# A change to a kernel

A Trainium2 kernel in raw Bass. Each change is traced through the code before it is run; then its result is given, and at the end why.

## The inputs

From the reference program:

~~~python
kernel_name = 'mk_vit_tower_cls_d4_tok_img1024_r4_820176'
~~~

The reference program's inputs, by name, type and shape:

~~~text
x: float32 [32, 3, 128, 128]
cls_tok: float32 [1, 1, 256]
L0_tok_W: float32 [256, 768]
L0_tok_b: float32 [256]
L0_attn_w_qkv: float32 [3072, 256]
L0_attn_w_proj: float32 [256, 1024]
L0_attn_b_proj: float32 [256]
L0_ffn_w1: float32 [256, 1024]
L0_ffn_b1: float32 [1024]
L0_ffn_w2: float32 [1024, 256]
L0_ffn_b2: float32 [256]
L1_attn_ln_gamma: float32 [256]
L1_attn_ln_beta: float32 [256]
L1_attn_w_qkv: float32 [3072, 256]
L1_attn_w_out: float32 [256, 1024]
L1_attn_b_out: float32 [256]
L1_ffn_Wg: float32 [256, 8]
L1_ffn_W1: float32 [8, 256, 512]
L1_ffn_W2: float32 [8, 256, 512]
L1_ffn_W3: float32 [8, 512, 256]
L2_attn_w_disp: float32 [256, 256]
L2_attn_b_disp: float32 [256]
L2_attn_w_val: float32 [256, 256]
L2_attn_b_val: float32 [256]
L2_attn_rel_pos_emb: float32 [32, 16]
L2_attn_w_state: float32 [16, 16]
L2_attn_b_state: float32 [16]
L2_attn_w_strain: float32 [16, 16]
L2_attn_b_strain: float32 [16]
L2_attn_w_state_i: float32 [16, 16]
L2_attn_w_state_j: float32 [16, 16]
L2_attn_w_pos: float32 [16, 16]
L2_attn_w_bond_out: float32 [16, 1]
L2_attn_b_bond_out: float32 [1]
L2_attn_w_damage: float32 [16, 16]
L2_attn_b_damage: float32 [16]
L2_attn_w_damage_out: float32 [16, 1]
L2_attn_b_damage_out: float32 [1]
L2_attn_w_cproj: float32 [256, 256]
L2_attn_b_cproj: float32 [256]
L2_ffn_wg: float32 [256, 16]
L2_ffn_bg: float32 [16]
L2_ffn_w1: float32 [16, 256, 64]
L2_ffn_b1: float32 [16, 64]
L2_ffn_w2: float32 [16, 64, 256]
L2_ffn_b2: float32 [16, 256]
L2_ffn_gamma: float32 [256]
L2_ffn_beta: float32 [256]
L3_attn_W_attn: float32 [256, 768]
L3_attn_b_attn: float32 [768]
L3_attn_W_proj: float32 [256, 256]
L3_attn_b_proj: float32 [256]
L3_ffn_Wg: float32 [256, 8]
L3_ffn_bg: float32 [8]
L3_ffn_W1: float32 [8, 256, 256]
L3_ffn_b1: float32 [8, 256]
L3_ffn_W2: float32 [8, 256, 256]
L3_ffn_b2: float32 [8, 256]
~~~

## The kernel

This version passes the check below. Parts that the changes do not touch are left out, as marked.

~~~python
import concourse.bass as bass
from concourse import mybir
from contextlib import ExitStack
f32 = mybir.dt.float32
bf16 = mybir.dt.bfloat16
ACT = mybir.ActivationFunctionType
ALU = mybir.AluOpType
AX = mybir.AxisListType
B, NPATCH, S, D = 32, 64, 65, 256
T = B * S
KC = D // 128
GS = 4
GT = GS * S
NG = B // GS
FT = 416
NF = T // FT
HEADS = 16
DH = 64
INNER = HEADS * DH
DH3 = D // HEADS
LAGS = 32
LN_EPS = 1e-5
NEG = -1e30
STEP = 2.0 ** -12
CLIP = 8.0 - STEP
HALF = STEP / 2 - 2.0 ** -22
MAGIC = 1.5 * 2.0 ** 23 * STEP
QK8 = 8.0
FMAGIC = 1.5 * 2.0 ** 15
SMAGIC = 1.5 * 2.0 ** 21
SFLOOR = 31.5 / 256
class Ctx:
    pass
def flat(ap):
    return ap.rearrange("p a b -> p (a b)")
def steps(nc, k, st, n):
    g = st.enter_context(nc.Fori(0, n))
    st.callback(nc.all_engine_barrier, sems_to_clear=k.step_sems)
    return g, st.enter_context(nc.Block())
def layernorm(nc, k, src, dst, affine=None):
    sums, variance = k.ps[0:2], k.ps[2:4]
    k.norms += 1
    with ExitStack() as st:
        def sb(name, shape):
            return st.enter_context(nc.sbuf_tensor(f"{name}_{k.norms}", shape, f32))
        XC = sb("ln_centred", [128, 2, KC, FT])
        SQ = sb("ln_squares", [128, 2, KC, FT])
        SD = sb("ln_std", [128, 2, FT])
        RS = sb("ln_rstd", [128, 2, FT])
        block = st.enter_context(nc.Block())
        cols = [slice(t * FT, (t + 1) * FT) for t in range(NF)]
        @block.tensor
        def _(pe):
            for t in range(NF + 1):
                if t < NF:
                    if t >= 2:
                        pe.wait_ge(k.centred, t - 1)
                    for c in range(KC):
                        mm = nc.tensor.matmul(sums[t % 2][:, 0:FT], k.MEAN[:, :], src[:, c, cols[t]],
                                              start=(c == 0), stop=(c == KC - 1))
                    mm.then_inc(k.summed, 1)
                if t >= 1:
                    pe.wait_ge(k.squared, t)
                    if t >= 3:
                        pe.wait_ge(k.rooted, t - 2)
                    for c in range(KC):
                        mm = nc.tensor.matmul(variance[(t - 1) % 2][:, 0:FT], k.MEAN[:, :],
                                              SQ[:, (t - 1) % 2, c, :], start=(c == 0), stop=(c == KC - 1))
                    mm.then_inc(k.varied, 1)
        @block.scalar
        def _(act):
            for t in range(NF + 1):
                if t < NF:
                    act.wait_ge(k.centred, t + 1)
                    if t >= 2:
                        act.wait_ge(k.varied, t - 1)
                    nc.scalar.activation(SQ[:, t % 2], XC[:, t % 2], ACT.Square).then_inc(k.squared, 1)
                if t >= 1:
                    act.wait_ge(k.varied, t)
                    if t >= 3:
                        act.wait_ge(k.inverted, t - 2)
                    nc.scalar.activation(SD[:, (t - 1) % 2], variance[(t - 1) % 2][:, 0:FT], ACT.Sqrt,
                                         bias=k.EPS[:, 0:1]).then_inc(k.rooted, 1)
            if affine:
                for t in range(NF):
                    act.wait_ge(k.normed, t + 1)
                    for c in range(KC):
                        nc.scalar.activation(dst[:, c, cols[t]], dst[:, c, cols[t]], ACT.Identity,
                                             scale=affine[:, c:c + 1],
                                             bias=affine[:, KC + c:KC + c + 1]).then_inc(k.shifted, 1)
        @block.vector
        def _(dve):
            for t in range(NF + 1):
                if t < NF:
                    dve.wait_ge(k.summed, t + 1)
                    if t >= 2:
                        dve.wait_ge(k.squared, t - 1)
                        dve.wait_ge(k.normed, t - 1)
                    nc.vector.tensor_tensor(XC[:, t % 2], src[:, :, cols[t]],
                                            sums[t % 2][:, 0:FT].unsqueeze(1).to_broadcast([128, KC, FT]),
                                            ALU.subtract).then_inc(k.centred, 1)
                if t >= 1:
                    u = t - 1
                    dve.wait_ge(k.rooted, u + 1)
                    if u >= 2:
                        dve.wait_ge(k.normed, u - 1)
                    nc.vector.reciprocal(RS[:, u % 2], SD[:, u % 2]).then_inc(k.inverted, 1)
                    dve.wait_ge(k.inverted, u + 1)
                    dve.wait_ge(k.centred, u + 1)
                    nc.vector.tensor_tensor(dst[:, :, cols[u]], XC[:, u % 2],
                                            RS[:, u % 2].unsqueeze(1).to_broadcast([128, KC, FT]),
                                            ALU.mult).then_inc(k.normed, 1)
    nc.all_engine_barrier(sems_to_clear=k.step_sems)
def tokens(nc, k):
    with ExitStack() as st:
        P = st.enter_context(nc.sbuf_tensor("patches", [128, 6, B * NPATCH], f32))
        WT = st.enter_context(nc.sbuf_tensor("tok_w", [128, 6, D], f32))
        block = st.enter_context(nc.Block())
        G = GS * NPATCH
        Hs = k.H[:, :, :].rearrange("p k (b s) -> p k b s", s=S)
        @block.sync
        def _(sp):
            sp.dma_start(WT[:, :, :], k.d["tok_W"].rearrange("j p n -> p j n")).then_inc(k.tok_w, 16)
            sp.dma_start(k.TOKB[:, :], k.d["tok_b"]).then_inc(k.tok_w, 16)
            sp.dma_start(k.CLS[:, :], k.d["cls"]).then_inc(k.tok_w, 16)
            for g in range(NG):
                sp.dma_start(P[:, :, g * G:(g + 1) * G],
                             k.d["patches"][:, :, g * G:(g + 1) * G].rearrange("j p n -> p j n")).then_inc(k.patch[g], 16)
            for dst, src in k.small_loads:
                sp.dma_start(dst, src).then_inc(k.small, 16)
            k.load_attn(sp, 0)
            sp.wait_ge(k.small, 16 * len(k.small_loads))
        @block.gpsimd
        def _(pool):
            nc.gpsimd.memset(k.MEAN[:, :], 1.0 / D).then_inc(k.consts, 1)
            nc.gpsimd.memset(k.ONES[:, :], 1.0).then_inc(k.consts, 1)
            nc.gpsimd.memset(k.EPS[:, 0:1], LN_EPS).then_inc(k.consts, 1)
            nc.gpsimd.memset(k.EPS[:, 1:2], 0.25).then_inc(k.consts, 1)
            nc.gpsimd.memset(k.ZEROS[:, :], 0.0).then_inc(k.consts, 1)
        @block.tensor
        def _(pe):
            pe.wait_ge(k.tok_w, 48)
            for g in range(NG):
                pe.wait_ge(k.patch[g], 16)
                for m in range(KC):
                    n = g * KC + m
                    if n >= 4:
                        pe.wait_ge(k.evicted, n - 3)
                    for j in range(6):
                        mm = nc.tensor.matmul(k.ps[n % 4][:, 0:G], WT[:, j, m * 128:(m + 1) * 128],
                                              P[:, j, g * G:(g + 1) * G], start=(j == 0), stop=(j == 5))
                    mm.then_inc(k.filled, 1)
        @block.scalar
        def _(act):
            act.wait_ge(k.tok_w, 48)
            for g in range(NG):
                for m in range(KC):
                    n = g * KC + m
                    act.wait_ge(k.filled, n + 1)
                    nc.scalar.activation(Hs[:, m, g * GS:(g + 1) * GS, 1:S],
                                         k.ps[n % 4][:, 0:G].rearrange("p (b s) -> p b s", s=NPATCH),
                                         ACT.Identity, bias=k.TOKB[:, m:m + 1]).then_inc(k.evicted, 1)
        @block.vector
        def _(dve):
            dve.wait_ge(k.tok_w, 48)
            for m in range(KC):
                nc.vector.tensor_copy(Hs[:, m, :, 0], k.CLS[:, m:m + 1].to_broadcast([128, B])).then_inc(k.centred, 1)
    nc.all_engine_barrier(sems_to_clear=k.step_sems)
HALF_TILES = 8 + GS
SLOT_TILES = [range(0, 3), range(3, 6), range(6, 8), range(8, 10), range(10, 12), range(12, 14), range(14, 16),
              range(16, 18), range(18, 20), range(20, 22), range(22, 24)]
NU = 2 * GS
def qkv_tile(t):
    half, r = 1 - t // HALF_TILES, t % HALF_TILES
    if r < 8:
        return half, (r // 4) * 8 + 4 * half + r % 4, None
    return half, None, r - 8
def qkv_product(nc, k, bank, x, t):
    half, m, s = qkv_tile(t)
    for c in range(KC):
        if s is None:
            mm = nc.tensor.matmul(bank[:, 0:GT], k.WQKV[:, c, m * 128:(m + 1) * 128], x[:, c, :],
                                  start=(c == 0), stop=(c == KC - 1))
        else:
            a = 2 * INNER + half * 512
            mm = nc.tensor.matmul(bank[0:S, :], x[:, c, s * S:(s + 1) * S], k.WQKV[:, c, a:a + 512],
                                  start=(c == 0), stop=(c == KC - 1))
    return mm
def qkv_place(QK, V, t):
    half, m, s = qkv_tile(t)
    if s is None:
        return QK[:, m, :], 128, GT
    return V[:, s, half * 512:half * 512 + 512], S, 512
def attention_fixed_point(nc, k):
    W = 2 * GT
    wsem, wcount = k.attn_loaded[0]
    with ExitStack() as st:
        def sb(name, shape, dt=f32):
            return st.enter_context(nc.sbuf_tensor(name, shape, dt))
        X = [sb("a0_x", [128, KC, GT]), sb("a0_x_next", [128, KC, GT])]
        QK = sb("a0_qk", [128, 16, GT])
        V = sb("a0_v", [S, GS, INNER])
        OT = sb("a0_out", [128, 8, GT])
        C = sb("a0_clipped", [128, 4, 512])
        SG = sb("a0_sign", [128, 4, 512], bf16)
        SC = sb("a0_scores", [S, 2, W])
        SS = sb("a0_score_sign", [S, 2, W], bf16)
        E = sb("a0_exp", [S, 2, W])
        LD = sb("a0_log_den", [S, W])
        RD = sb("a0_rden", [S, 2, W])
        PR = sb("a0_probs", [S, 2, W])
        CO = sb("a0_out_clipped", [128, GT])
        SO = sb("a0_out_sign", [128, GT], bf16)
        Z = sb("a0_proj", [128, KC, GT])
        lin, PV = k.ps[0:3], k.ps[3]
        Sc = [k.PS[:, 4:6], k.PS[:, 6:8]]
        def product(pe, i, t):
            if i >= 3:
                pe.wait_ge(k.clipped, i - 2)
            qkv_product(nc, k, lin[i % 3], X[t // HALF_TILES], t).then_inc(k.filled, 1)
        def sign(act, i, t):
            _, n, w = qkv_place(QK, V, t)
            act.wait_ge(k.clipped, i + 1)
            if i >= 4:
                act.wait_ge(k.moved, i - 3)
            nc.scalar.activation(SG[0:n, i % 4, 0:w], C[0:n, i % 4, 0:w], ACT.Sign).then_inc(k.signed, 1)
        def clip(dve, i, t):
            _, n, w = qkv_place(QK, V, t)
            dve.wait_ge(k.filled, i + 1)
            if i >= 4:
                dve.wait_ge(k.rounded, i - 3)
            nc.vector.tensor_scalar(C[0:n, i % 4, 0:w], lin[i % 3][0:n, 0:w], CLIP, -CLIP, ALU.min,
                                    ALU.max).then_inc(k.clipped, 1)
        def move(dve, i, t):
            _, n, w = qkv_place(QK, V, t)
            dve.wait_ge(k.signed, i + 1)
            nc.vector.scalar_tensor_tensor(C[0:n, i % 4, 0:w], SG[0:n, i % 4, 0:w], -HALF, C[0:n, i % 4, 0:w],
                                           ALU.mult, ALU.add).then_inc(k.moved, 1)
        def rounds(dve, i, t):
            dst, n, w = qkv_place(QK, V, t)
            dve.wait_ge(k.moved, i + 1)
            nc.vector.tensor_scalar(dst, C[0:n, i % 4, 0:w], MAGIC, -MAGIC, ALU.add, ALU.add).then_inc(k.rounded, 1)
        def truncate(dve, i, tiles, last):
            clip(dve, i, tiles[i])
            if i >= 1:
                move(dve, i - 1, tiles[i - 1])
            if i >= 2:
                rounds(dve, i - 2, tiles[i - 2])
            if last:
                if i >= 1:
                    rounds(dve, i - 1, tiles[i - 1])
                move(dve, i, tiles[i])
                rounds(dve, i, tiles[i])
        with nc.Block() as block:
            tiles = range(HALF_TILES, 2 * HALF_TILES)
            @block.gpsimd
            def _(pool):
                nc.gpsimd.tensor_copy(X[1][:, :, :], k.XN[:, :, 0:GT]).then_inc(k.xg, 1)
            @block.tensor
            def _(pe):
                pe.wait_ge(wsem, wcount)
                pe.wait_ge(k.xg, 1)
                for i, t in enumerate(tiles):
                    product(pe, i, t)
            @block.scalar
            def _(act):
                for i, t in enumerate(tiles):
                    sign(act, i, t)
            @block.vector
            def _(dve):
                for i in range(len(tiles)):
                    truncate(dve, i, tiles, i == len(tiles) - 1)
        nc.all_engine_barrier(sems_to_clear=k.step_sems)
        def step(g, block, more):
            Hg = k.H[:, :, bass.ds(g * GT, GT)]
            slots = SLOT_TILES if more else SLOT_TILES[:5] + [range(0)] * 6
            NT = 2 * HALF_TILES if more else HALF_TILES
            @block.gpsimd
            def _(pool):
                nc.gpsimd.tensor_copy(X[0][:, :, :], k.XN[:, :, bass.ds(g * GT, GT)]).then_inc(k.xg, 1)
                if more:
                    nc.gpsimd.tensor_copy(X[1][:, :, :], k.XN[:, :, bass.ds((g + 1) * GT, GT)]).then_inc(k.xg, 1)
            @block.tensor
            def _(pe):
                def qkv(tiles):
                    for t in tiles:
                        if t in (0, HALF_TILES):
                            pe.wait_ge(k.xg, 1 + t // HALF_TILES)
                        product(pe, t, t)
                for u in range(NU + 3):
                    todo = list(slots[u])
                    if u < NU:
                        h, s = u // GS, u % GS
                        if u == GS:
                            pe.wait_ge(k.rounded, 8)
                        if u >= 2:
                            pe.wait_ge(k.logged, u - 1)
                        for j in range(4):
                            for r in range(2):
                                mm = nc.tensor.matmul(Sc[u % 2][0:S, r, j * S:(j + 1) * S],
                                                      QK[r * 64:r * 64 + 64, 8 + 4 * h + j, s * S:(s + 1) * S],
                                                      QK[r * 64:r * 64 + 64, 4 * h + j, s * S:(s + 1) * S],
                                                      start=True, stop=True)
                        mm.then_inc(k.scored, 1)
                    qkv(todo[:1])
                    if 1 <= u <= NU:
                        v = u - 1
                        pe.wait_ge(k.exped, v + 1)
                        for r in range(2):
                            mm = nc.tensor.matmul(Sc[v % 2][0:S, r, 0:GT], k.ONES[0:S, 0:S],
                                                  E[:, v % 2, r * GT:(r + 1) * GT], start=True, stop=True)
                        mm.then_inc(k.summed, 1)
                    qkv(todo[1:2])
                    if 2 <= u <= NU + 1:
                        v = u - 2
                        h, s = v // GS, v % GS
                        pe.wait_ge(k.probs, v + 1)
                        if v == GS:
                            pe.wait_ge(k.rounded, HALF_TILES)
                        if v >= 1:
                            pe.wait_ge(k.out_clipped, v)
                        for j in range(4):
                            for r in range(2):
                                head = 8 * h + 2 * j + r
                                mm = nc.tensor.matmul(PV[r * 64:r * 64 + 64, j * S:(j + 1) * S],
                                                      V[:, s, head * DH:(head + 1) * DH],
                                                      PR[:, v % 2, r * GT + j * S:r * GT + (j + 1) * S],
                                                      start=True, stop=True)
                        mm.then_inc(k.weighted, 1)
                    qkv(todo[2:])
                pe.wait_ge(k.clipped, NT)
                pe.wait_ge(k.out_done, NU)
                for m in range(KC):
                    for j in range(8):
                        mm = nc.tensor.matmul(lin[m][:, 0:GT], k.WPROJ[:, j, m * 128:(m + 1) * 128], OT[:, j, :],
                                              start=(j == 0), stop=(j == 7))
                    mm.then_inc(k.projected, 1)
            @block.scalar
            def _(act):
                for u in range(NU + 3):
                    todo = list(slots[u])
                    if u < NU:
                        act.wait_ge(k.score_clipped, u + 1)
                        if u >= 2:
                            act.wait_ge(k.score_moved, u - 1)
                        nc.scalar.activation(SS[:, u % 2], SC[:, u % 2], ACT.Sign).then_inc(k.score_signed, 1)
                    if u >= 3:
                        v = u - 3
                        act.wait_ge(k.out_clipped, v + 1)
                        if v >= 1:
                            act.wait_ge(k.out_moved, v)
                        nc.scalar.activation(SO[:, :], CO[:, :], ACT.Sign).then_inc(k.out_signed, 1)
                    for t in todo[:1]:
                        sign(act, t, t)
                    if 1 <= u <= NU:
                        v = u - 1
                        act.wait_ge(k.summed, v + 1)
                        if v >= 1:
                            act.wait_ge(k.inverted, v)
                        nc.scalar.activation(LD[:, :].rearrange("p (r c) -> p r c", r=2), Sc[v % 2][0:S, :, 0:GT],
                                             ACT.Ln).then_inc(k.logged, 1)
                    if u < NU:
                        act.wait_ge(k.score_done, u + 1)
                        if u >= 2:
                            act.wait_ge(k.multiplied, u - 1)
                            act.wait_ge(k.summed, u - 1)
                        nc.scalar.activation(E[:, u % 2], SC[:, u % 2], ACT.Exp, scale=1.0 / QK8).then_inc(k.exped, 1)
                    if 1 <= u <= NU:
                        act.wait_ge(k.logged, v + 1)
                        if v >= 2:
                            act.wait_ge(k.multiplied, v - 1)
# ... lines 372 to 381 left out
                def qkv(tiles):
                    for t in tiles:
                        if t == HALF_TILES:
                            dve.wait_ge(k.scored, GS)
                        if t == 2 * HALF_TILES - GS + 2:
                            dve.wait_ge(k.weighted, GS)
                        truncate(dve, t, range(NT), t == NT - 1)
# ... lines 389 to 455 left out
def ffn_piecewise(nc, k):
    NH = 8
    wsem, wcount = k.ffn0_loaded
    with ExitStack() as st:
        def sb(name, shape):
            return st.enter_context(nc.sbuf_tensor(name, shape, f32))
        SH = sb("f0_shifted", [128, 2, FT])
        XQ = sb("f0_rounded", [128, 2, FT])
        XS = sb("f0_left", [128, 2, FT])
        Y0 = sb("f0_y0", [128, 2, FT])
        Y1 = sb("f0_y1", [128, 2, FT])
        DY = sb("f0_dy", [128, 2, FT])
        HID = sb("f0_hidden", [128, NH, FT])
        OQ = sb("f0_out", [128, KC, FT])
# ... lines 470 to 489 left out
        def _(act):
            for m in range(NH):
                act.wait_ge(k.floored, m + 1)
                if m >= 2:
                    act.wait_ge(k.added, m - 1)
                    act.wait_ge(k.subtracted, m - 1)
                nc.scalar.activation(Y0[:, m % 2], XS[:, m % 2], ACT.Gelu).then_inc(k.gelu0, 1)
                nc.scalar.activation(Y1[:, m % 2], XS[:, m % 2], ACT.Gelu, bias=k.EPS[:, 1:2]).then_inc(k.gelu1, 1)
        @block.gpsimd
        def _(pool):
            for m in range(NH):
                pool.wait_ge(k.gelu0, m + 1)
                pool.wait_ge(k.gelu1, m + 1)
                if m >= 2:
                    pool.wait_ge(k.multiplied, m - 1)
                nc.gpsimd.tensor_tensor(DY[:, m % 2], Y1[:, m % 2], Y0[:, m % 2], ALU.subtract).then_inc(k.subtracted, 1)
# ... lines 506 to 521 left out
            def interpolate(m):
                dve.wait_ge(k.subtracted, m + 1)
                dve.wait_ge(k.offset, m + 1)
                nc.vector.scalar_tensor_tensor(DY[:, m % 2], XQ[:, m % 2], 4.0, DY[:, m % 2], ALU.mult,
                                               ALU.mult).then_inc(k.multiplied, 1)
                dve.wait_ge(k.multiplied, m + 1)
                nc.vector.tensor_tensor(DY[:, m % 2], DY[:, m % 2], Y0[:, m % 2], ALU.add).then_inc(k.added, 1)
                dve.wait_ge(k.added, m + 1)
                nc.vector.tensor_scalar(HID[:, m, :], DY[:, m % 2], FMAGIC, -FMAGIC, ALU.add, ALU.add).then_inc(k.rounded, 1)
# ... lines 531 to 542 left out
def attention_softmax(nc, k):
    NV, NQK = 2 * GS, 2 * INNER // 128
    NLIN = NV + NQK
    NU = 2 * GS
    W = 2 * GT
    wsem, wcount = k.attn_loaded[1]
    with ExitStack() as st:
        def sb(name, shape, dt=f32):
            return st.enter_context(nc.sbuf_tensor(name, shape, dt))
        XG = sb("a1_x", [128, KC, GT])
        QK = sb("a1_qk", [128, NQK, GT])
        V = sb("a1_v", [S, GS, INNER])
        OT = sb("a1_out", [128, 8, GT])
        SM = sb("a1_probs", [S, 2, W])
        PT = sb("a1_probs_t", [S, 2, W])
        MX = sb("a1_max", [S, 2, 8])
        SUM = sb("a1_sum", [S, 2, 8])
# ... lines 560 to 564 left out
        def _(pool):
            nc.gpsimd.tensor_copy(XG[:, :, :], k.XN[:, :, bass.ds(g * GT, GT)]).then_inc(k.xg, 1)
# ... lines 567 to 681 left out
def gates(nc, k, kind, E, WG, bias, store):
    NCH = B * E // 128
    SLOTS = S // 2
    k.gates += 1
    with ExitStack() as st:
        def sb(name, shape):
            return st.enter_context(nc.sbuf_tensor(f"{name}_{k.gates}", shape, f32))
        L = sb("logits", [S, B, E])
        KEY = sb("gate_key", [S, B, E])
# ... lines 691 to 694 left out
        KM = sb("gate_keymax", [S, B])
        DEN = sb("gate_denominator", [S, E])
        WT = sb("gate_transposed", [128, NCH, S])
        if kind == "slots":
            GE = sb("slot_ge", [128, S, S])
            TRI = sb("slot_earlier", [128, S, S])
            ROW = sb("slot_row", [128, S])
            COL = sb("slot_column", [128, S])
        block = st.enter_context(nc.Block())
        def per_expert(m):
            return m.unsqueeze(2).to_broadcast([S, B, E])
        @block.tensor
        def _(pe):
            pe.wait_ge(k.gate_w, 16 * k.gate_loads)
            for b in range(B):
                for c in range(KC):
                    mm = nc.tensor.matmul(k.ps[0][0:S, b * E:(b + 1) * E], k.XN[:, c, b * S:(b + 1) * S], WG[:, c, :],
                                          start=(c == 0), stop=(c == KC - 1))
            mm.then_inc(k.filled, 1)
            pe.wait_ge(k.routed, 1)
            for j in range(NCH):
                mm = nc.tensor.transpose(k.ps[1][:, j * S:(j + 1) * S], flat(L[:, :, :])[:, j * 128:(j + 1) * 128],
                                         k.IDENT[0:S, 0:S])
            mm.then_inc(k.transposed, 1)
        @block.scalar
        def _(act):
            act.wait_ge(k.centred, 1)
            if kind == "top2":
                nc.scalar.activation(M2[:, :], M2[:, :], ACT.Exp).then_inc(k.exped, 1)
            else:
                nc.scalar.activation(L[:, :, :], L[:, :, :], ACT.Exp).then_inc(k.exped, 1)
# ... lines 726 to 728 left out
            def link(ins):
                chain[0] += 1
                ins.then_inc(k.moved, 1)
                dve.wait_ge(k.moved, chain[0])
            def first_max(onehot, v, m):
                link(nc.vector.reduce_max(m, v, AX.X))
                link(nc.vector.tensor_tensor(KEY[:, :, :], v, per_expert(m), ALU.is_equal))
                link(nc.vector.tensor_tensor(KEY[:, :, :], KEY[:, :, :],
                                             k.RANKS[:, 0:E].unsqueeze(1).to_broadcast([S, B, E]), ALU.mult))
                link(nc.vector.reduce_max(KM[:, :], KEY[:, :, :], AX.X))
                link(nc.vector.tensor_tensor(onehot, KEY[:, :, :], per_expert(KM[:, :]), ALU.is_equal))
# ... lines 740 to 799 left out
        def _(sp):
            if kind == "slots":
                sp.dma_start(flat(TRI[:, :, :]), k.d["tri"].to_broadcast([128, S * S])).then_inc(k.arrived0, 16)
            sp.wait_ge(k.gated, 1)
            for j in range(NCH):
                sp.dma_start(store.rearrange("b e s -> (b e) s")[j * 128:(j + 1) * 128, :], WT[:, j, :]).then_inc(k.stored, 16)
            k.stores += 16 * NCH
            sp.wait_ge(k.stored, k.stores)
    nc.all_engine_barrier(sems_to_clear=k.step_sems)
def experts(nc, k, kind, E, store, weights, WIDTH, NF1):
    PAIR = kind == "swiglu"
    TY_SLOTS = 2
    k.mixtures += 1
    with ExitStack() as st:
        def sb(name, shape):
            return st.enter_context(nc.sbuf_tensor(f"{name}_{k.mixtures}", shape, f32))
        GR = sb("gate_rows", [128, 2, T])
        SU = sb("expert_act", [128, 2, FT])
        HID = sb("expert_hidden", [128, 2, NF1, FT])
        TY = sb("expert_out", [128, TY_SLOTS, FT])
        W = [k.WB[:, x * WIDTH:(x + 1) * WIDTH] for x in range(2)]
        def load(sp, x, e, sem):
            sp.dma_start(W[x], weights[bass.ds(e, 1)].rearrange("a p n -> p (a n)")).then_inc(sem, 16)
            sp.dma_start(GR[:, x, :].rearrange("p (a b s) -> p a b s", a=1, s=S),
                         store[:, bass.ds(e, 1), :].rearrange("b a s -> a b s").unsqueeze(0)
                         .to_broadcast([128, 1, B, S])).then_inc(sem, 16)
        with nc.Block() as first:
            @first.sync
            def _(sp):
                load(sp, 0, 0, k.first_expert)
                k.first_loads += 32
                sp.wait_ge(k.first_expert, k.first_loads)
        i, block = steps(nc, k, st, E // 2)
        @block.sync
        def _(sp):
            load(sp, 1, 2 * i + 1, k.loaded)
            sp.wait_ge(k.projected, NF)
            sp.wait_ge(k.gated, KC * NF)
            load(sp, 0, (2 * i + 2) % E, k.prefetched)
            sp.wait_ge(k.prefetched, 32)
# ... lines 840 to 923 left out
def windows(nc, k, skewed):
    R = GS * KC
    PAD = S + LAGS - 1
    SLOTS = 8
    LAG = [16 * half + 4 * q + i for half in range(2) for i in range(4) for q in range(4)]
    with ExitStack() as st:
        def sb(name, shape, dt=f32):
            return st.enter_context(nc.sbuf_tensor(name, shape, dt))
        XG = sb("w_x", [128, KC, GT])
        DP = sb("w_disp", [128, R, PAD])
        WSUM = sb("w_sums", [128, 2, R, PAD])
        MD = sb("w_mean_diff", [128, R, S])
        ST = sb("w_state", [128, R, S])
        AS, BS, AD, BD = (sb(f"w_{n}", [128, R, S]) for n in ("as", "bs", "ad", "bd"))
        U = sb("w_inner", [128, SLOTS, 2, R, S])
        SIG = sb("w_sigmoid", [128, GT])
        LG = sb("w_logits", [128, 2, KC, GT])
        WS = sb("w_weights", [S, GS, LAGS, HEADS])
        MX = sb("w_max", [S, GS, HEADS])
        SUM = sb("w_sum", [S, GS, HEADS])
        g, block = steps(nc, k, st, NG)
        P = k.A2W
        DISP, STRAIN, NSTRAIN, WJ, WI, WDAM, STATE = P["disp"], P["strain"], P["nstrain"], P["wj"], P["wi"], P["wdam"], P["state"]
        def rows(ap, m):
            return ap[:, m * GS:(m + 1) * GS, :]
        def cols(bank):
            return bank[:, 0:GT].rearrange("p (b s) -> p b s", s=S)
        @block.gpsimd
        def _(pool):
            nc.gpsimd.tensor_copy(XG[:, :, :], k.XN[:, :, bass.ds(g * GT, GT)]).then_inc(k.xg, 1)
            nc.gpsimd.memset(DP[:, :, 0:LAGS - 1], 0.0).then_inc(k.padded, 1)
        @block.tensor
        def _(pe):
            def zeros(half, first):
                for bank in range(4 * half, 4 * half + 4):
                    mm = nc.tensor.matmul(k.ps[bank][:, 0:GT], k.ZEROB[:, 0:128], k.ZEROB[:, 0:GT],
                                          start=first, stop=not first)
                return mm
# ... lines 962 to 1072 left out
            def by_head(s):
                return WS[:, s].rearrange("p j c -> p c j")
# ... lines 1075 to 1096 left out
        def _(sp):
            sp.wait_ge(k.zeroed, 16 * B)
            for s in range(GS):
                sp.wait_ge(k.probs, s + 1)
                sp.dma_start(skewed[bass.ds(g * GS + s, 1)].rearrange("a (t c) -> t (a c)", c=(PAD + 1) * HEADS)[:, 0:LAGS * HEADS],
                             WS[:, s].rearrange("p j c -> p (j c)")).then_inc(k.loaded, 16)
            sp.wait_ge(k.loaded, 16 * GS)
def windows_out(nc, k, skewed):
    PAD = S + LAGS - 1
    NB = 4 * GS
    with ExitStack() as st:
        def sb(name, shape, dt=f32):
            return st.enter_context(nc.sbuf_tensor(name, shape, dt))
        XG = sb("wo_x", [128, KC, GT])
        V = sb("wo_v", [S, GS, D])
        WD = sb("wo_weights", [S, GS, S * HEADS])
        PT = sb("wo_weights_t", [S, 2, GT])
        ON = sb("wo_out", [S, 2, D])
        OT = sb("wo_out_t", [128, KC, GT])
# ... lines 1116 to 1118 left out
        def _(sp):
            for s in range(GS):
                sp.dma_start(WD[:, s, :],
                             skewed[bass.ds(g * GS + s, 1), 0:S * PAD * HEADS]
                             .rearrange("a (t c) -> t (a c)", c=PAD * HEADS)[:, (LAGS - 1) * HEADS:]).then_inc(k.arrived[s], 16)
            for s in range(GS):
                sp.wait_ge(k.arrived[s], 16)
        @block.gpsimd
        def _(pool):
            nc.gpsimd.tensor_copy(XG[:, :, :], k.XN[:, :, bass.ds(g * GT, GT)]).then_inc(k.xg, 1)
# ... lines 1129 to 1178 left out
        def _(act):
            for n in range(NB):
                act.wait_ge(k.transposed, n + 1)
                if n >= 2:
                    act.wait_ge(k.weighted, n - 1)
                nc.scalar.activation(PT[:, n % 2], k.ps[2 + n % 2][0:S, 0:GT], ACT.Copy).then_inc(k.copied, 1)
# ... lines 1185 to 1207 left out
        def _(pe):
            pe.wait_ge(k.a2_w, 16 * k.a2_loads)
            nc.tensor.matmul(k.ps[0][:, 0:LAGS], k.WPOS[:, :], k.REL[:, :], start=True, stop=True).then_inc(k.filled, 1)
        @block.scalar
        def _(act):
            act.wait_ge(k.a2_w, 16 * k.a2_loads)
            act.wait_ge(k.filled, 1)
            nc.scalar.activation(k.POS[:, :], k.ps[0][:, 0:LAGS], ACT.Copy).then_inc(k.evicted, 1)
            nc.scalar.mul(k.A2W["nstrain"], k.A2W["strain"], -1.0).then_inc(k.evicted, 1)
            act.wait_ge(k.evicted, 2)
        @block.vector
        def _(dve):
            dve.wait_ge(k.gate_w, 16 * k.gate_loads)
            nc.vector.memset(k.ZEROB[:, :], 0.0).then_inc(k.copied, 1)
            nc.vector.tensor_copy(k.EXB[:, :], k.EX[:, :]).then_inc(k.copied, 1)
    nc.all_engine_barrier(sems_to_clear=k.step_sems)
def ffn_slots(nc, k, store):
    NH = 8
    with ExitStack() as st:
        def sb(name, shape, dt=f32):
            return st.enter_context(nc.sbuf_tensor(name, shape, dt))
        SEL = sb("f2_selected", [16, T])
        SELB = sb("f2_selected_bf16", [16, T], bf16)
        GL = sb("f2_gelu", [128, 2, FT])
        HID = sb("f2_hidden", [128, NH, FT])
        with nc.Block() as first:
            @first.sync
            def _(sp):
                sp.dma_start(SEL[:, :].rearrange("p (b s) -> p b s", s=S), store.rearrange("b e s -> e b s")).then_inc(k.selected, 16)
            @first.vector
            def _(dve):
                dve.wait_ge(k.selected, 16)
                nc.vector.tensor_copy(SELB[:, :], SEL[:, :]).then_inc(k.selected, 1)
# ... lines 1241 to 1263 left out
        def _(act):
            for m in range(NH):
                act.wait_ge(k.filled, m + 1)
                if m >= 2:
                    act.wait_ge(k.hidden, m - 1)
                nc.scalar.activation(GL[:, m % 2], k.ps[m % 3][:, 0:FT], ACT.Gelu, bias=k.F2B1[:, m:m + 1]).then_inc(k.gelu0, 1)
        @block.vector
        def _(dve):
            for m in range(NH):
                dve.wait_ge(k.gelu0, m + 1)
                nc.vector.tensor_tensor(HID[:, m, :], GL[:, m % 2], k.ps[3 + m % 3][:, 0:FT], ALU.mult).then_inc(k.hidden, 1)
            dve.wait_ge(k.projected, 1)
            for m in range(KC):
                x = k.XN[:, m, cols]
                nc.vector.tensor_tensor(x, x, k.ps[6 + m][:, 0:FT], ALU.add).then_inc(k.added, 1)
def add_normed(nc, k):
    with nc.Block() as block:
        @block.vector
        def _(dve):
            nc.vector.tensor_tensor(k.H[:, 0, :], k.H[:, 0, :], k.XN[:, 0, :], ALU.add).then_inc(k.added, 1)
        @block.gpsimd
        def _(pool):
            nc.gpsimd.tensor_tensor(k.H[:, 1, :], k.H[:, 1, :], k.XN[:, 1, :], ALU.add).then_inc(k.added, 1)
    nc.all_engine_barrier(sems_to_clear=k.step_sems)
def attention_narrow(nc, k):
    NQK = 4
    NU = KC * GS
    W = 2 * GT
    with ExitStack() as st:
        def sb(name, shape, dt=f32):
            return st.enter_context(nc.sbuf_tensor(name, shape, dt))
        XG = sb("a3_x", [128, KC, GT])
        QK = sb("a3_qk", [128, NQK, GT])
        V = sb("a3_v", [S, GS, D])
        KX = sb("a3_keys", [128, 2, 8, S])
        SM = sb("a3_probs", [S, 2, W])
        PT = sb("a3_probs_t", [S, 2, W])
        MX = sb("a3_max", [S, 2, 8])
        SUM = sb("a3_sum", [S, 4, 8])
        ON = sb("a3_out", [S, 2, 128])
        OT = sb("a3_out_t", [128, KC, GT])
# ... lines 1305 to 1308 left out
        def _(pool):
            nc.gpsimd.tensor_copy(XG[:, :, :], k.XN[:, :, bass.ds(g * GT, GT)]).then_inc(k.xg, 1)
            pool.wait_ge(k.evicted, NQK)
            for u in range(NU):
                s, c = u // 2, u % 2
                if u >= 2:
                    pool.wait_ge(k.scored, u - 1)
                nc.gpsimd.tensor_tensor(KX[:, u % 2], QK[:, 2 + c, s * S:(s + 1) * S].unsqueeze(1).to_broadcast([128, 8, S]),
                                        k.HEADM[:, :].unsqueeze(2).to_broadcast([128, 8, S]), ALU.mult).then_inc(k.spread, 1)
# ... lines 1318 to 1439 left out
def write_out(nc, k, out):
    with nc.Block() as block:
        @block.sync
        def _(sp):
            sp.dma_start(out.rearrange("k p n -> p k n"), k.H[:, :, :]).then_inc(k.stored, 16)
            if k.dev:
                sp.wait_ge(k.gate_w, 16 * k.gate_loads); sp.wait_ge(k.a2_w, 16 * k.a2_loads); sp.wait_ge(k.zeroed, 16 * B)
                if k.dev > 4: sp.wait_ge(k.a2f_w, 32); sp.wait_ge(k.a3_w, 32)
            sp.wait_ge(k.stored, k.stores + 16)
STEP_SEMS = ("filled evicted logged summed centred squared varied rooted inverted normed shifted xg "
# ... lines 1450 to 1454 left out
def tower(nc, d, out, last=9):
    ctx = ExitStack()
    with ctx:
# ... lines 1458 to 1462 left out
        def sb(name, shape, dt=f32):
            return ctx.enter_context(nc.sbuf_tensor(name, shape, dt))
        def sem(name):
            return ctx.enter_context(nc.semaphore(name))
# ... lines 1467 to 1519 left out
        k.PS = ctx.enter_context(nc.psum_tensor("banks", [128, 8, 512], f32))
# ... lines 1521 to 1541 left out
        gate1, gate2, gate3 = (nc.dram_tensor(f"gates_{i}", (B, e, S), f32, kind="Internal").ap()
                               for i, e in ((1, 8), (2, 16), (3, 8)))
        skewed = nc.dram_tensor("skewed_weights", (B, S * (S + LAGS) * HEADS), f32, kind="Internal").ap()
        def load_block2(sp):
            for dst, n in k.gate_list:
                sp.dma_start(dst, d[n]).then_inc(k.gate_w, 16)
            for dst, n in k.a2_list:
                sp.dma_start(dst, d[n]).then_inc(k.a2_w, 16)
            for b in range(B):
                sp.dma_start(skewed[b:b + 1].rearrange("a (t c) -> t (a c)", c=(S + LAGS) * HEADS), k.ZEROS[:, :]).then_inc(k.zeroed, 16)
        def load_attn1(sp):
            load_attn(sp, 1)
        def load_late(sp):
            sp.dma_start(k.F2W1, d["f2w1"].rearrange("k p n -> p k n")).then_inc(k.a2f_w, 16)
            sp.dma_start(k.F2W2, d["f2w2"].rearrange("k p n -> p k n")).then_inc(k.a2f_w, 16)
            sp.dma_start(k.A3W, d["a3w"].rearrange("k p n -> p k n")).then_inc(k.a3_w, 16)
            sp.dma_start(k.A3P, d["a3p"].rearrange("k p n -> p k n")).then_inc(k.a3_w, 16)
        def load_attn(sp, i):
            sp.dma_start(k.WQKV, d[f"attn{i}_wqkv"].rearrange("k p n -> p k n")).then_inc(k.attn_w, 16)
            sp.dma_start(k.WPROJ, d[f"attn{i}_wproj"].rearrange("k p n -> p k n")).then_inc(k.attn_w, 16)
            if i == 0:
                sp.dma_start(k.F0W1, d["ffn0_w1"].rearrange("k p n -> p k n")).then_inc(k.ffn0_w, 16)
                sp.dma_start(k.F0W2, d["ffn0_w2"].rearrange("k p n -> p k n")).then_inc(k.ffn0_w, 16)
        k.load_attn = load_attn
        def issue(loads):
            with nc.Block() as block:
                @block.sync
                def _(sp):
                    loads(sp)
# ... lines 1571 to 1608 left out
def laid_out(x):
    import numpy as np
    def chunks(w):
        return np.ascontiguousarray(w.reshape(w.shape[0] // 128, 128, -1))
    def column(*bs):
        return np.ascontiguousarray(np.concatenate([b.reshape(-1, 128) for b in bs]).T)
# ... lines 1615 to 1631 left out
    def inner(w):
        return np.ascontiguousarray(chunks(w).transpose(1, 0, 2))
    def heads(w):
        out = np.zeros((128, 128), w.dtype)
        for h in range(8):
            out[16 * h:16 * h + 16, 16 * h:16 * h + 16] = w
        return out
    def every(b):
        return np.tile(b, 128 // b.size)
    def rows(b, n=S):
        return np.ascontiguousarray(np.broadcast_to(b, (n, b.size)))
# ... lines 1643 to 1670 left out
    a["wpos"] = np.ascontiguousarray(np.tile(x["L2_attn_w_pos"], (1, 8)))
    a["invc"] = rows(1.0 / np.minimum(np.arange(S) + 1, LAGS), 128).astype(f)
    a["lmask"] = np.where(np.arange(S)[:, None] + np.arange(LAGS)[None, :] < LAGS - 1, f(NEG), f(0))
    def expert(*ws):
        return np.concatenate([chunks(w).transpose(1, 0, 2).reshape(128, -1) for w in ws], axis=1)
# ... lines 1676 to 1681 left out
def kernel(**inputs):
# ... lines 1683 to 1687 left out
    d = {n[3:]: nc.dram_tensor(n, v.shape, mybir.dt.from_np(v.dtype), kind="ExternalInput").ap()
         for n, v in arrays.items()}
    out = nc.dram_tensor("out_h", (KC, 128, T), f32, kind="ExternalOutput").ap()
# ... lines 1691 to 1694 left out
def program(inputs, last=9):
    import concourse.bacc as bacc
    nc = bacc.Bacc("TRN2", target_bir_lowering=False, num_devices=1)
    arrays = {f"in_{n}": v for n, v in laid_out(inputs).items()}
    d = {n[3:]: nc.dram_tensor(n, v.shape, mybir.dt.from_np(v.dtype), kind="ExternalInput").ap()
         for n, v in arrays.items()}
    out = nc.dram_tensor("out_h", (KC, 128, T), f32, kind="ExternalOutput").ap()
    tower(nc, d, out, last)
    return nc, arrays
~~~

## The check

Each version is built for the chip and then run in the instruction-level simulator with its race detector on. The run must end, and the outputs must be finite and agree with the reference within bounds. A version can fail by a data race, a semaphore race, a deadlock, NaN or inf, wrong values, a read of memory that it has not written, or a refusal by the build. The simulator fills memory that was never written with NaN and refuses most reads of bytes that still belong to an earlier tile. The race detector takes semaphore waits and drains, with what follows from them, as order. Queue order serves between TensorE's matmuls and transposes, except in the row-tile case below; on another engine it does not order a compute instruction's write after an earlier compute instruction's read, whatever the distance. It also counts as data races, when nothing orders them, two engines on one PSUM bank and 32-partition quadrant, reads included; two matmuls from different row tiles of one tiling mode into one bank and quadrant; and two Pool instructions in which different Q7 cores both read or both write the same 16 partitions, the cores being counted from each operand's start partition. A wait on an engine's compute instruction covers its earlier compute instructions. Most reads of SBUF or PSUM bytes last written under another tensor's name are refused, padding included.

## Change 1, to the kernel above

~~~diff
--- before.py
+++ after.py
@@ -167,8 +167,7 @@
                 nc.vector.tensor_copy(Hs[:, m, :, 0], k.CLS[:, m:m + 1].to_broadcast([128, B])).then_inc(k.centred, 1)
     nc.all_engine_barrier(sems_to_clear=k.step_sems)
 HALF_TILES = 8 + GS
-SLOT_TILES = [range(0, 3), range(3, 6), range(6, 8), range(8, 10), range(10, 12), range(12, 14), range(14, 16),
-              range(16, 18), range(18, 20), range(20, 22), range(22, 24)]
+SLOT_TILES = [range(0, 2), range(2, 4), range(4, 7), range(7, 9), range(9, 11), range(11, 13), range(13, 15), range(15, 17), range(17, 19), range(19, 21), range(21, 24)]
 NU = 2 * GS
 def qkv_tile(t):
     half, r = 1 - t // HALF_TILES, t % HALF_TILES
~~~

### Trace

1. The diff has one hunk.
   - `SLOT_TILES` keeps 11 entries but moves their borders. Old: 0-2, 3-5, 6-7, 8-9, 10-11, 12-13, 14-15, 16-17, 18-19, 20-21, 22-23. New: 0-1, 2-3, 4-6, 7-8, 9-10, 11-12, 13-14, 15-16, 17-18, 19-20, 21-23.
   - It touches the order of the QKV products in `step`, so banks `lin[0..2]`, buffers `C`, `SG`, `QK`, `V`, and semaphores `filled`, `clipped`, `signed`, `moved`, `rounded`.

2. Coverage with `more` true: the new ranges join without a gap, from 0 to 23, so 24 tiles match `NT = 2 * HALF_TILES` = 24. The bank `lin[i % 3]` and slot `i % 4` follow the tile number, not the slot, so their guards (`pe.wait_ge(k.clipped, i - 2)`, `dve.wait_ge(k.rounded, i - 3)`) are unchanged. This part closes.

3. Coverage with `more` false: `SLOT_TILES[:5] + [range(0)] * 6`. Old first five entries end at 12, exactly `HALF_TILES`. New ones end at 11, so tile 11 is never produced. PE then meets `pe.wait_ge(k.clipped, NT)` with NT = 12, while only 11 products exist. `t == NT - 1` is also never true, so the closing `rounds` calls are skipped. Such a step cannot end. The call that passes `more` is left out.

4. Is an earlier wait short in the ordinary step? PE at u = 4 (`u == GS`) runs `pe.wait_ge(k.rounded, 8)` before scoring and before `qkv(todo[:1])` of slot 4. The count of `rounded` must come from tiles in slots 0 to 3.
   - `truncate(dve, i, ...)` does `clip` of i, `move` of i-1 and `rounds` of i-2. After tile i without `last`, `rounded` is i-1.
   - First trips: i = 0 and i = 1 give 0, i = 2 gives 1. Middle: i = 5 gives 4.
   - Old slots 0 to 3 held tiles 0 to 9; i = 9 rounds tile 7, so the count is exactly 8 and the wait passes.
   - New slots 0 to 3 hold tiles 0 to 8; i = 8 rounds tile 6, so the count is 7.

5. Can tile 9 reach the Vector queue without PE passing that wait? `truncate` of 9 begins with `clip`, which has `dve.wait_ge(k.filled, i + 1)` = 10. The increments of `filled` come from `product`, and tile 9's product is the first of slot 4, behind the wait on PE's own queue. At that point `filled` is at most 9. The `rounds` of tile 7 stands after that `clip` in the same call. The `last` branch needs t = 23 (or 11), so it does not help. The cycle is: PE waits for `rounded` 8, Vector waits for `filled` 10, and `filled` 10 needs PE.

6. Could a leftover value of `rounded` lift 7 to 8? The prologue ends with `nc.all_engine_barrier(sems_to_clear=k.step_sems)`, and `steps` registers the same clear. The name `rounded` is printed in `STEP_SEMS`, so it starts from 0. Part of the Vector loop is left out, but the printed `qkv` helper on Vector sends each tile through `truncate`, and the old count of 8 came out exactly from it. No extra increment is suggested.

7. The prologue uses `tiles = range(HALF_TILES, 2 * HALF_TILES)` and does not read `SLOT_TILES`; its last call passes `last` true, giving 12 rounds. It ends normally.

8. Other guards: at v = 4 (u = 6) PE waits for `rounded` 12, which needs tile 13. New slot 6 issues 13 and 14 through `qkv(todo[:1])` and `qkv(todo[1:2])` before it, so that wait would be met. Overwriting of half 0 is guarded by `dve.wait_ge(k.scored, GS)` at tile 12, in slot 5 both before and after, once scores 0 to 3 are issued. The wait on `weighted` at tile 22 stands in slot 10 before and after. These raise no race.

9. Ranking: the first fault is the PE wait for `rounded` 8 in the first attention step, where only 7 can arrive on any schedule. The missing tile 11 would stop a step with `more` false later on. No unordered access is found before that stop. The forecast is a hang in the first step of `attention_fixed_point`.

Verdict before the run: it deadlocks (chance of passing: 2 in 100).

### Result

The version deadlocked.

~~~text
DeadlockException: Deadlock detected!
simulate(): machine quiescent with 5 timeline(s) still parked — deadlock:
  Core 0: DVE waits for PE, PE waits for DVE.
  The program has branches, so an instruction said to be still to come may never run.
  Core 0: DVE is stuck at I-1265 (EventSemaphore, just before kernel.py:395): scored (Sem114) is 4 and must be >= 5. PE I-707 (Matmult, kernel.py:299) adds 1 on each pass of its loop, and PE is stuck in that loop at I-788; 35 more instructions would add to it.
  Core 0: PE is stuck at I-788 (EventSemaphore, just before kernel.py:299): rounded (Sem113) is 7 and must be >= 8. DVE I-1187 (TensorScalarPtr, kernel.py:241) adds 1 on each pass of its loop, and DVE is stuck in that loop at I-1265; 44 more instructions would add to it.
  Core 0: ACT is stuck at I-1029 (EventSemaphore, just before kernel.py:345): score_clipped (Sem127) is 4 and must be >= 5. DVE I-1163 (TensorScalarPtr, kernel.py:395) adds 1 on each pass of its loop, and DVE is stuck in that loop at I-1265; 15 more instructions would add to it.
  Core 0: SP is stuck at I-1548 (EventSemaphore): barrier_Pool_Activation_PE_DVE_SP_release (Sem97) is 0 and must be >= 1. PL I-1551 (EventSemaphore, just before kernel.py:449) would add 4, but comes 1 instruction after I-1550, where PL is stuck; 53 more instructions would add to it.
  ... the rest is left out
~~~

## Trying a fix

Steps 4 and 5 found the stop: PE at I-788 needs `rounded` 8 and has 7, while DVE at I-1265 needs `scored` 5 and has 4. Step 3 found its companion in the same list: the first five entries end at tile 10, so a step with `more` false lacks tile 11.

~~~diff
--- before.py
+++ after.py
@@ -168,5 +168,5 @@
     nc.all_engine_barrier(sems_to_clear=k.step_sems)
 HALF_TILES = 8 + GS
-SLOT_TILES = [range(0, 2), range(2, 4), range(4, 7), range(7, 9), range(9, 11), range(11, 13), range(13, 15), range(15, 17), range(17, 19), range(19, 21), range(21, 24)]
+SLOT_TILES = [range(0, 2), range(2, 4), range(4, 7), range(7, 10), range(10, 12), range(12, 13), range(13, 15), range(15, 17), range(17, 19), range(19, 21), range(21, 24)]
 NU = 2 * GS
 def qkv_tile(t):
~~~

Slots 0 to 3 now end with tile 9, whose `truncate` rounds tile 7 and brings `rounded` to 8. Slots 0 to 4 end with tile 11, so the short step reaches NT = 12. Tile 13 still precedes the wait for 12 at u = 6. The new risk is a third tile at u = 3 or u = 10 in left-out Vector and Scalar code; `todo[2:]` is likely handled in every slot, as slot 2 already ran with three. Chance of passing: 91 in 100.

The patched version passed the check.

The run confirms the patched table as a whole (the patched version was not run on a chip). It cures the fault: tile 9 really is produced before u = 4, and no wait was touched. The mend for the short step was not tested alone. The patch gives up the change's two-tile slot 3 and leaves one tile in slot 5; the other nine slot sizes stay. The forecast's `todo[2:]` on left-out lines was a guess, marked likely.

## Why change 1 failed

The rule comes from the code: a wait is met only by increments that can occur before it, and `rounds` runs two tiles late. Before the change, slots 0 to 3 held tiles 0 to 9, exactly enough for `pe.wait_ge(k.rounded, 8)`, with nothing to spare. A chip would be harmed too: by the code, its engines would wait on the same counts and the kernel would hang (not run).

The trace in hindsight. The forecast was right, and step 4 decided it.

Step 5, "Vector waits for `filled` 10": the message has VectorE parked earlier, at `scored` 4 of 5, before tile 9's `clip`.

Step 6, "`rounded` is printed in `STEP_SEMS`": the printed part of that string lacks it. The message's 7 settles that nothing was left over.

Step 3, "PE then meets `pe.wait_ge(k.clipped, NT)`": two waits come first, `rounded` 8, then at v = 4 `rounded` 12, where tiles 0 to 10 give only 9. By the printed code, its missing tile 11 is a second fault wherever `step` is called with `more` false (that call is left out), and the failing run never reached it. The patched version ends its first five slots with tile 11 and lacks this fault.

Step 8's first claim rested partly on left-out VectorE lines.

To carry over. When a table that spreads pipelined work over slots is redrawn, recount at each fixed wait how many tiles have finished, with the pipeline's lag subtracted. Also check every prefix of the table that another path takes, as `SLOT_TILES[:5]` is here.
